# A change to a kernel

A Trainium2 kernel in raw Bass. Each change is traced through the code before it is run; then its result is given, and at the end why.

## The inputs

The reference program's inputs, by name, type and shape:

~~~text
x: float32 [8, 256, 128]
ctx_1024: float32 [8, 256, 128]
L0_attn_W_qkv: float32 [384, 128]
L0_attn_b_qkv: float32 [384]
L0_attn_W_out: float32 [128, 128]
L0_attn_b_out: float32 [128]
L0_xattn_Wq: float32 [128, 128]
L0_xattn_bq: float32 [128]
L0_xattn_Wk: float32 [128, 128]
L0_xattn_bk: float32 [128]
L0_xattn_Wv: float32 [128, 128]
L0_xattn_bv: float32 [128]
L0_ffn_scores: float32 [512, 8]
L0_ffn_expert_weights: float32 [512, 2]
L0_ffn_top_experts: int32 [512, 2]
L0_ffn_w1: float32 [128, 1024]
L0_ffn_w2: float32 [1024, 128]
L1_attn_W_qkv: float32 [384, 128]
L1_attn_b_qkv: float32 [384]
L1_xattn_Wq: float32 [128, 128]
L1_xattn_bq: float32 [128]
L1_xattn_Wk: float32 [128, 128]
L1_xattn_bk: float32 [128]
L1_xattn_Wv: float32 [128, 128]
L1_xattn_bv: float32 [128]
L1_xattn_Wo: float32 [128, 128]
L1_xattn_bo: float32 [128]
L1_ffn_routing_token: float32 [128]
L1_ffn_gamma_l: float32 [128]
L1_ffn_w1_l: float32 [64, 128]
L1_ffn_b1_l: float32 [64]
L1_ffn_w2_l: float32 [128, 64]
L1_ffn_b2_l: float32 [128]
L1_ffn_gamma_h: float32 [128]
L1_ffn_w1_h: float32 [512, 128]
L1_ffn_b1_h: float32 [512]
L1_ffn_w2_h: float32 [128, 512]
L1_ffn_b2_h: float32 [128]
~~~

## The kernel

This version passes the check below. Parts that the changes do not touch are left out, as marked.

~~~python
import concourse.bass as bass
from concourse import mybir
from contextlib import ExitStack
import numpy as np
fp32 = mybir.dt.float32
bf16 = mybir.dt.bfloat16
int32 = mybir.dt.int32
ALU = mybir.AluOpType
ACT = mybir.ActivationFunctionType
AX = mybir.AxisListType
B, S, D = 8, 256, 128
P = 128
NT = S // P
H, DH = 16, 8
HP = H // 2
ROWS = P // 2
MAXROW = ROWS - 2
UW = DH + 1
# ... lines 19 to 23 left out
L = 4
FT = 4
NF = 8
# ... lines 27 to 33 left out
RANKED = 5
# ... lines 35 to 44 stand in the diff
        def sb(name, shape, dt=fp32):
# ... lines 46 to 50 left out
        x_all = sb("x_all", [P, B * NT, D])
        ctxT = sb("ctxT", [P, B * S])
        ident = sb("ident", [P, P])
        ident_bf = sb("ident_bf", [P, P], bf16)
        minus_half = sb("minus_half", [P, FT])
        one_rows = sb("one_rows", [2, S], bf16)
        w_att = sb("w_att", [P, L, 4, D])
        b_qkv = sb("b_qkv", [P, L, 3])
        bv_cols = sb("bv_cols", [P, 2, P])
        b_vo = sb("b_vo", [P, L, 2, D])
# ... lines 61 to 65 left out
        qkf = sb("qkf", [P, 2, 2, S])
        rest = sb("rest", [P, 2, S])
        parts = sb("parts", [P, 2, 2, 3, S], bf16)
        stack = sb("stack", [P, 3, 2, HP, S], bf16)
# ... lines 70 to 72 left out
        negmax = sb("negmax", [P, 2, NT, H], bf16)
        maxrow = sb("maxrow", [DH, 2, 2, S], bf16)
# ... lines 75 to 78 left out
        oT = sb("oT", [P, 2, S])
        k_ctx = sb("k_ctx", [P, B * S])
        v_ctx = sb("v_ctx", [P, B, NT, D])
        v_one = sb("v_one", [P, 2, NT, D])
# ... lines 83 to 85 left out
        probT1 = sb("probT1", [P, 2, NT * S])
# ... lines 87 to 92 left out
        f_xn = sb("f_xn", [P, FT, D])
        f_xnT = sb("f_xnT", [P, FT * P])
        f_hT = probT[:, :, :, :].rearrange("p h t q -> p (h t q)").rearrange("p (f q) -> p f q", f=NF)
        f_w1 = sb("f_w1", [P, NF, P])
        f_w2 = sb("f_w2", [P, NF, D])
        f_ew = sb("f_ew", [P, FT, 2])
        f_wsum = sb("f_wsum", [P, FT])
# ... lines 100 to 144 left out
        s1_ps = [ps(f"s1_ps{i}", [P, NT, S]) for i in range(3)]
        s2_ps = [ps(f"s2_ps{i}", [P, NT, S]) for i in range(2)]
        pv_ps = [ps("pv_ps", [P, 2, S]), s1_ps[2]]
# ... lines 148 to 153 stand in the diff
        kv_psum, kv_copied, v_ctx_ready = sem("kv_psum"), sem("kv_copied"), sem("v_ctx_ready")
# ... lines 155 to 159 left out
        xnT_psum, xnT_ready, qk_psum, qk_ready = sem("xnT_psum"), sem("xnT_ready"), sem("qk_psum"), sem("qk_ready")
        part1_ready, rest_ready, parts_ready = sem("part1_ready"), sem("rest_ready"), sem("parts_ready")
        v_psum, v_ready = sem("v_psum"), sem("v_ready")
        bv_ready, fold_psum, bias_folded = sem("bv_ready"), sem("fold_psum"), sem("bias_folded")
        stacked, first_keys = [sem(f"stacked{i}") for i in range(3)], sem("first_keys")
        s1_psum, max_ready, maxT_psum, maxT_ready = sem("s1_psum"), sem("max_ready"), sem("maxT_psum"), sem("maxT_ready")
# ... lines 166 to 169 left out
        biased, x_ready = sem("biased"), sem("x_ready")
        causal_step = sem("causal_step")
        sc_psum, mask_step, negmax1_ready, bias_ready, prob_ready = (
            sem("sc_psum"), sem("mask_step"), sem("negmax1_ready"), sem("bias_ready"), sem("prob_ready"))
        probT_psum, probT_ready, o1_psum, inv1_ready, x_mid = (
            sem("probT_psum"), sem("probT_ready"), sem("o1_psum"), sem("inv1_ready"), sem("x_mid"))
        f_in, f_stats_ready, f_mv_ready, f_rstd_ready, f_xn_ready = (
            sem("f_in"), sem("f_stats_ready"), sem("f_mv_ready"), sem("f_rstd_ready"), sem("f_xn_ready"))
        f_xnT_psum, f_xnT_ready, f_h_psum, f_h_ready, f_y_psum, f_wsum_ready, f_x = (
            sem("f_xnT_psum"), sem("f_xnT_ready"), sem("f_h_psum"), sem("f_h_ready"), sem("f_y_psum"), sem("f_wsum_ready"), sem("f_x"))
# ... lines 180 to 193 left out
        def wait_stacked(eng, n):
            if n == 0:
                eng.wait_ge(first_keys, STACKED // 2)
# ... lines 197 to 202 stand in the diff
            if lo == B and lo + AHEAD_C <= i + 3 < lo + B:
# ... lines 204 to 229 stand in the diff
        def max_head(h):
# ... lines 231 to 236 stand in the diff
            return (prep_ps, out_ps2)[b % 2][:, 0, :].rearrange("p (t d) -> p t d", d=D)
        def split(eng, m):
            n, u = m, m % 2
            eng.wait_ge(qk_ready, 2 * item(m) + 2)
            if m >= 1:
                eng.wait_ge(parts_ready, m)
            if m >= 2:
                wait_stacked(eng, m - 2)
            eng.tensor_copy(parts[:, u, :, 0, :], qkf[:, u]).then_inc(part1_ready, 1)
            eng.wait_ge(part1_ready, n + 1)
            eng.tensor_tensor(rest[:, :, :], qkf[:, u], parts[:, u, :, 0, :], ALU.subtract).then_inc(rest_ready, 1)
            eng.tensor_tensor(parts[:, u, :, 1, :], qkf[:, u], parts[:, u, :, 0, :], ALU.subtract).then_inc(rest_ready, 1)
            eng.wait_ge(rest_ready, 2 * n + 2)
            eng.tensor_tensor(parts[:, u, :, 2, :], rest[:, :, :], parts[:, u, :, 1, :], ALU.subtract).then_inc(parts_ready, 1)
            eng.wait_ge(parts_ready, n + 1)
        @block.sync
        def _(sp):
            def load_x(c):
                tiles = slice(4 * c, 4 * c + 4)
# ... lines 256 to 310 left out
        def _(pool):
# ... lines 312 to 325 left out
            def rstd_step_(n):
                u = n % 2
                pool.wait_ge(mv_ready, NT * (n + 1))
                pool.tensor_scalar(rstd[:, u, :], mv[:, u, :, 1], EPS, None, ALU.add).then_inc(rstd_step, 1)
                pool.wait_ge(rstd_step, n + 1)
# ... lines 331 to 337 stand in the diff
                pool.tensor_tensor(x2, x2, b_vo[:, l, 1:2, :].broadcast_to([P, NT, D]), ALU.add).then_inc(biased, 1)
# ... lines 339 to 388 left out
            def f_rstd_step():
                pool.wait_ge(f_mv_ready, FT)
                pool.tensor_scalar(f_rstd[:, :], f_mv[:, :, 1], EPS, None, ALU.add).then_inc(f_rstd_ready, 1)
                pool.wait_ge(f_rstd_ready, 1)
                pool.tensor_tensor(f_rstd[:, :], f_rstd[:, :], minus_half[:, :], ALU.pow).then_inc(f_rstd_ready, 1)
# ... lines 394 to 402 stand in the diff
                        rstd_step_(0)
# ... lines 404 to 431 left out
        def _(act):
            def exps(n, h):
# ... lines 434 to 437 left out
                act.activation(probT[:, c % 8], s2_ps[c % 2][:, :, :], ACT.Exp, scale=DH ** -0.5).then_inc(exp_ready, 1)
            def xnT_copy(n):
# ... lines 440 to 446 stand in the diff
                act.activation(xnT[:, n % 2, :], bank[:, 0, :], ACT.Copy).then_inc(xnT_ready, 1)
# ... lines 448 to 462 stand in the diff
                               bias=b_qkv[:, 1, 1:2]).then_inc(kv_copied, 1)
                act.activation(v_ctx[:, b].rearrange("p t d -> p (t d)"), s2_ps[b % 2][:, 1, :], ACT.Copy).then_inc(kv_copied, 1)
            def max_copy(n, hf):
# ... lines 466 to 472 stand in the diff
                act.dma_start(max_rows(s3, 0)[:, HP // 2 * hf:HP // 2 * (hf + 1), :], maxrow[:, u, hf, :]).then_inc(max_in[s3][hf], 16)
            def u_copy(n):
                act.wait_ge(pv_psum, NG * n + NG)
                if n >= 2:
                    act.wait_ge(u_psum, n - 1)
                act.activation(uT[:, n % 2], pv_ps[0][:, :, :], ACT.Copy).then_inc(uT_ready, 1)
# ... lines 479 to 501 left out
            def oT_copy(n):
                act.wait_ge(oT_psum, n + 1)
                if n >= 2:
# ... lines 505 to 521 stand in the diff
                act.activation(probT1[:, r % 2, 0:w], s2_ps[r % 2][:, :, :].rearrange("p t q -> p (t q)")[:, 0:w],
# ... lines 523 to 529 stand in the diff
                    act.activation(f_hT[:, f, :], s2_ps[f % 2][:, :, :].rearrange("p t q -> p (t q)"),
                                   ACT.Gelu_apprx_tanh).then_inc(f_h_ready, 1)
# ... lines 532 to 535 left out
            load_ctx(0)
# ... lines 537 to 579 stand in the diff
                        for _ in range(KV_AT.get(i, ()).count(h)):
# ... lines 581 to 627 left out
        def _(dve):
            dve.memset(one_rows[:, :], 1.0).then_inc(ones_ready, 1)
            def prepare_v_aug(slots, count):
                dve.memset(v_aug[:, slots].rearrange("p s t h d -> p (s t h d)"), 0.0).then_inc(v_aug_ready, 1)
                dve.wait_ge(v_aug_ready, count + 1)
# ... lines 633 to 649 stand in the diff
                    dve.wait_ge(stats_ready, NT * n + k + 1)
# ... lines 651 to 667 left out
            def fold_bias(e):
# ... lines 669 to 671 left out
                dve.tensor_tensor(b_out, bank, b_out, ALU.add).then_inc(bias_folded, 1)
            def row_max(n, h):
                c = H * n + h
# ... lines 675 to 681 stand in the diff
                dve.wait_ge(u_psum, n + 1)
# ... lines 683 to 690 left out
            def residual(n):
                dve.wait_ge(y_psum, n + 1)
                dve.wait_ge(biased, n + 1)
# ... lines 694 to 715 stand in the diff
                                      negate=True).then_inc(negmax1_ready, 1)
# ... lines 717 to 720 left out
                if r >= 2:
                    dve.wait_ge(prob_ready, NT * (r - 1))
# ... lines 723 to 729 stand in the diff
                dve.wait_ge(o1_psum, r + 1)
                for k in range(NT):
                    i = dve.scalar_tensor_tensor(out=x_all[:, first + k, :], in0=out_ps[:, k * D:(k + 1) * D],
                                                 scalar=den_inv1[:, r % 2, k:k + 1], in1=x_all[:, first + k, :],
# ... lines 734 to 740 stand in the diff
                for k in range(FT):
                    dve.bn_aggr(f_mv[:, k, :], f_stats[:, k, :]).then_inc(f_mv_ready, 1)
            def f_apply():
                dve.wait_ge(f_rstd_ready, 2)
                for k in range(FT):
                    dve.tensor_scalar(f_xn[:, k, :], x_all[:, k, :], f_mv[:, k, 0:1], f_rstd[:, k:k + 1],
                                      ALU.subtract, ALU.mult).then_inc(f_xn_ready, 1)
                dve.wait_ge(f_in, 48)
                dve.tensor_tensor(f_wsum[:, :], f_ew[:, :, 0], f_ew[:, :, 1], ALU.add).then_inc(f_wsum_ready, 1)
# ... lines 750 to 757 stand in the diff
                for k in range(NT):
                    dve.bn_stats(z_stats[:, b % 2, k, :], x_all[:, last_tiles(b).start + k, :]).then_inc(z_stats_ready, 1)
# ... lines 760 to 797 left out
# ... lines 798 to 828 stand in the diff
                    for h in range(H):
                        ln = x if lo else i + 3
                        if h == at(lo, 0, 1) and ln is not None and ln != 1:
                            ln_stats(ln)
                            if ln == 0:
# ... lines 834 to 839 stand in the diff
# ... lines 840 to 945 left out
        def _(pe):
            pe.wait_ge(pool_const, 4)
            def xn_transpose(n):
# ... lines 949 to 951 left out
                for k in range(NT):
# ... lines 953 to 959 stand in the diff
                i = pe.matmul(prep_ps[:, 0, :], w_att[:, l, 0, :], xnT[:, u, :], start=True, stop=True)
# ... lines 961 to 965 left out
            def kv_project(b):
# ... lines 967 to 972 left out
                first = S * b
                pe.matmul(s2_ps[b % 2][:, 0, :], w_att[:, 1, 1, :], ctxT[:, first:first + S], start=True, stop=True)
                for k in range(NT):
                    i = pe.matmul(s2_ps[b % 2][:, 1, k * D:(k + 1) * D], ctxT[:, first + k * P:first + (k + 1) * P], w_att[:, 1, 2, :],
# ... lines 977 to 983 stand in the diff
                    i = pe.matmul(bank[:, 0, k * D:(k + 1) * D], src, w_att[:, l, 2, :], start=True, stop=True)
                i.then_inc(v_psum, 1)
            def fold_matmul(e):
                bank = (out_ps[:, 0:D], prep_ps[:, 0, 0:D])[e]
                pe.wait_ge(bv_ready, 2)
                pe.matmul(bank, bv_cols[:, e, :], w_att[:, (0, 3)[e], 3, :], start=True, stop=True).then_inc(fold_psum, 1)
# ... lines 990 to 996 stand in the diff
                rows = slice(ROWS * (h % 2), ROWS * (h % 2) + MAXROW + 1)
                i = pe.matmul(s2_ps[c % 2][:, k, :], stack[rows, s3, 1, h // 2, k * P:(k + 1) * P], stack[rows, s3, 0, h // 2, :],
# ... lines 999 to 1001 left out
            def scores_for_max(n, h, k):
# ... lines 1003 to 1009 stand in the diff
            def both_scores(n, h, second, first):
                c, d = H * n + h, H * (n + 1) + h
# ... lines 1012 to 1042 left out
            def u_transpose(n):
# ... lines 1044 to 1049 stand in the diff
                        i = pe.transpose(out_ps[:, c:c + P], uT[:, n % 2, hf, k * P:(k + 1) * P], ident[:, :])
# ... lines 1051 to 1056 left out
            def xr_transpose(b):
                pe.wait_ge(xr_ready, b + 1)
                for k in range(NT):
                    i = pe.transpose(prep_ps[:, 0, k * P:(k + 1) * P], xr[:, b % 2, k, :], ident[:, :])
                i.then_inc(xrT_psum, 1)
# ... lines 1062 to 1068 stand in the diff
                pe.wait_ge(s_tok_ready, b + 1)
                if b == 0:
                    pe.wait_ge(max_ready, 2 * H * B)
# ... lines 1072 to 1081 left out
            def up(q, chunks=range(NC)):
                for f in chunks:
                    c = NC * q + f
                    if c >= 2:
# ... lines 1086 to 1106 stand in the diff
                bank = s2_ps[r % 2][:, :, :].rearrange("p t q -> p (t q)")
                for q, k, c in prob_tiles(n):
# ... lines 1109 to 1223 stand in the diff
                            prep_free = (maxT_ready, 2 * i + 2)
# ... lines 1225 to 1244 left out
                        if h == 10 and has(i + 1, lo):
                            if prep_free:
                                pe.wait_ge(*prep_free)
                            max_transpose(i + 1, 0)
                            prep_free = (maxT_ready, 2 * (i + 1) + 1)
# ... lines 1250 to 1256 stand in the diff
                            prep_free = (v_ready, v_count(x))
# ... lines 1258 to 1369 left out
~~~

## The check

Each version is built for the chip and then run in the instruction-level simulator with its race detector on. The run must end, and the outputs must be finite and agree with the reference within bounds. A version can fail by a data race, a semaphore race, a deadlock, NaN or inf, wrong values, a read of memory that it has not written, or a refusal by the build. The simulator fills memory that was never written with NaN and refuses most reads of bytes that still belong to an earlier tile. The race detector takes semaphore waits and drains, with what follows from them, as order. Queue order serves between TensorE's matmuls and transposes, except in the row-tile case below; on another engine it does not order a compute instruction's write after an earlier compute instruction's read, whatever the distance. It also counts as data races, when nothing orders them, two engines on one PSUM bank and 32-partition quadrant, reads included; two matmuls from different row tiles of one tiling mode into one bank and quadrant; and two Pool instructions in which different Q7 cores both read or both write the same 16 partitions, the cores being counted from each operand's start partition. A wait on an engine's compute instruction covers its earlier compute instructions. Most reads of SBUF or PSUM bytes last written under another tensor's name are refused, padding included.

## Change 1, to the kernel above

~~~diff
--- before.py
+++ after.py
@@ -35,10 +35,20 @@
 TOP = 80.0
 LN2 = float(np.log(2.0))
 KV_AT = {-2: (15, 15, 15), -1: (1, 4, 7, 10, 13)}
-FIRST = (0, 1, B)
+FIRST = (0, 1, B, B + 1, B + 2)
 AHEAD = 2
 AHEAD_C = 3
 SELF = (0, 2)
+CROSS, CAUSAL, LAST = 1, 2, 3
+MIDDLE = ((CROSS, 2), (CROSS, 0), (CROSS, 1), (CROSS, 3), (CROSS, 4), (CAUSAL, 2), (CROSS, 5), (CROSS, 6), (CROSS, 7), (CAUSAL, 3),
+          (LAST, 2), (CAUSAL, 4), (CAUSAL, 5), (CAUSAL, 6), (LAST, 3), (CAUSAL, 7), (LAST, 4), (CAUSAL, 0), (CAUSAL, 1))
+WORK = tuple((0, b) for b in range(B)) + MIDDLE + tuple((LAST, b) for b in (5, 6, 7, 0, 1))
+MID_END = B + len(MIDDLE)
+IS_MID = tuple(l in (CROSS, CAUSAL) for l, b in WORK)
+LAST_AT = tuple(n for n in range(len(WORK)) if WORK[n][0] == LAST)
+FFN_STEP = B + 11
+PEEK = {FFN_STEP: 8, FFN_STEP + 1: 2, FFN_STEP + 2: 2, FFN_STEP + 3: 2, FFN_STEP + 4: 2}
+PEEKED = FFN_STEP + 5
 def build(nc, t):
     ctx = ExitStack()
     with ctx:
@@ -148,6 +158,7 @@
         prep_ps = ps("prep_ps", [P, 2, S])
         out_ps = ps("out_ps", [P, 512])
         prep_bf = prep_ps[:, :, :].bitcast(bf16)
+        peek_bf = s1_ps[2][:, :, :].bitcast(bf16)
         x_in = [sem(f"x_in{i}") for i in range(4)]
         w_in, w_cross_in, w_rest_in, b_rest_in = sem("w_in"), sem("w_cross_in"), sem("w_rest_in"), sem("b_rest_in")
         ctx_in = [sem(f"ctx_in{i}") for i in range(2)]
@@ -197,6 +208,14 @@
             eng.wait_ge(stacked[n % 3], STACKED * (n // 3 + 1) - (STACKED // 2 if n % 3 == 0 else 0))
         def has(n, lo):
             return lo <= n < lo + B
+        def layer(n):
+            return WORK[n][0]
+        def batch(n):
+            return WORK[n][1]
+        def place_of(l, b):
+            return WORK.index((l, b))
+        def mid(n):
+            return sum(IS_MID[:n])
         def prepared(i, lo):
             if lo == 0 and i + 3 < B + AHEAD:
                 return i + 3
@@ -204,26 +223,28 @@
                 return item(i + 3)
             return None
         def v_count(n):
-            return n + 1 if n < B else max(B, n + 1 - B)
+            return sum(l != CROSS for l, b in WORK[:n + 1])
         def in_middle(n):
-            return B + AHEAD <= n < 3 * B + AHEAD_C
+            return B + AHEAD <= n < MID_END
         def ahead(i, d):
-            return [n for n in (i + d, i + d + 1) if n - i == d + (n >= 3 * B) and in_middle(n)]
-        FFN_STEP = B + 5
+            return [i + d] if in_middle(i + d) else []
         def at(lo, first, second):
             return second if lo else first
         def steps_of(lo):
-            return range(-3, B) if lo == 0 else range(B - 1, 2 * B)
+            return range(-3, B) if lo == 0 else range(B, 2 * B)
         def item(m):
-            return m if m < B else m + 2 * B
-        def batch(n):
-            return n % B if n < 2 * B else (n + FT // NT) % B
+            return m if m < B else LAST_AT[m - B]
         def tiles(n):
             return slice(NT * batch(n), NT * batch(n) + NT)
         def last_tiles(b):
-            return tiles(3 * B + b)
+            return tiles(LAST_AT[b])
         def many(n):
-            return n if n < B else n - 2 * B
+            return n if n < B else B + LAST_AT.index(n)
+        def first_bank(c):
+            return s1_ps[2] if H * B <= c < H * (B + 1) else s1_ps[c % 3]
+        def peeks(i):
+            first = sum(count for step, count in PEEK.items() if step < i)
+            return range(first, first + PEEK.get(i, 0))
         out_ps2 = out_ps[:, :].rearrange("p (t q) -> p t q", q=S)
         def max_column(h):
             return h // 8 * 8 + h % 2 * 4 + h // 2 % 4
@@ -231,6 +252,12 @@
             return h ^ 1
         def up_bank(c):
             return (s1_ps if c < NC else s2_ps)[c % 2][:, :, :].rearrange("p t q -> p (t q)")
+        def max_bank(n, hf):
+            return (peek_bf if n == B else prep_bf)[0:DH, hf if n == B else 0, :]
+        def experts_down(i):
+            return range(2 * (i - FFN_STEP) - 2, 2 * (i - FFN_STEP)) if 0 < i - FFN_STEP <= FT // 2 else range(0)
+        def expert_bank(k):
+            return out_ps[:, S + D * (k % 2):S + D * (k % 2 + 1)]
         def heavy_bank(b):
             return s1_ps[b % 2][:, 0, :].rearrange("p (t d) -> p t d", d=D)
         def light_bank(b):
@@ -331,7 +358,7 @@
                 pool.tensor_tensor(rstd[:, u, :], rstd[:, u, :], minus_half[:, 0:NT], ALU.pow).then_inc(rstd_ready, 1)
             def add_bias(m):
                 n = item(m)
-                l = n // B
+                l = layer(n)
                 pool.wait_ge(bias_folded, 1 if l == 0 else 2)
                 pool.wait_ge(xn_ready, n + 1)
                 x2 = x_all[:, tiles(n), :]
@@ -394,9 +421,9 @@
             for lo in MANY:
                 if lo == B:
                     mask_of_ranks()
-                    for n in range(B, 3 * B + AHEAD_C):
+                    for n in range(B, MID_END):
                         rstd_step_(n)
-                        if n == B + 6:
+                        if n == FFN_STEP:
                             f_rstd_step()
                 for n in range(lo, lo + B):
                     if n == 0:
@@ -440,7 +467,7 @@
                 bank = pv_ps[0] if in_middle(n) else prep_ps
                 act.wait_ge(xnT_psum, n + 1)
                 if n >= 2:
-                    if (n - 2) // B == 1:
+                    if layer(n - 2) == CROSS:
                         act.wait_ge(qk_psum, n - 1)
                     else:
                         act.wait_ge(v_psum, v_count(n - 2))
@@ -448,15 +475,15 @@
             def qk_copy(n):
                 act.wait_ge(qk_psum, n + 1)
                 if n >= 2:
-                    if B <= n - 2 < 3 * B:
-                        act.wait_ge(sc_psum, n - 2 - B + 1)
+                    if IS_MID[n - 2]:
+                        act.wait_ge(sc_psum, mid(n - 2) + 1)
                     else:
                         act.wait_ge(parts_ready, many(n - 2) + 1)
                 if n == 0:
                     act.wait_ge(w_in, 48)
-                for a in range(1 if n // B == 1 else 2):
+                for a in range(1 if layer(n) == CROSS else 2):
                     act.activation(qkf[:, n % 2, a, :], prep_ps[:, a, :], ACT.Identity,
-                                   bias=b_qkv[:, n // B, a:a + 1]).then_inc(qk_ready, 2 if n // B == 1 else 1)
+                                   bias=b_qkv[:, layer(n), a:a + 1]).then_inc(qk_ready, 2 if layer(n) == CROSS else 1)
             def kv_copy(b):
                 act.wait_ge(kv_psum, b + 1)
                 act.activation(k_ctx[:, S * b:S * b + S], s2_ps[b % 2][:, 0, :], ACT.Identity,
@@ -466,7 +493,7 @@
                 act.wait_ge(maxT_psum, 2 * n + hf + 1)
                 if n >= 2:
                     act.wait_ge(max_in[(n - 2) % 3][hf], 16 * ((n - 2) // 3 + 1))
-                act.activation(maxrow[:, n % 2, hf, :], prep_bf[0:DH, 0, 0:S], ACT.Copy).then_inc(maxT_ready, 1)
+                act.activation(maxrow[:, n % 2, hf, :], max_bank(n, hf)[:, 0:S], ACT.Copy).then_inc(maxT_ready, 1)
             def place_max(n, hf):
                 u, s3 = n % 2, n % 3
                 act.wait_ge(maxT_ready, 2 * n + hf + 1)
@@ -505,17 +532,17 @@
                     act.wait_ge(y_psum, n - 1)
                 act.activation(oT[:, n % 2, :], out_ps[:, 0:S], ACT.Copy).then_inc(oT_ready, 1)
             def softmax_exps(n):
-                r = n - B
+                r = mid(n)
                 act.wait_ge(bias_ready, r + 1)
                 if r >= 2:
                     act.wait_ge(probT_psum, r - 1)
                 for k in range(NT):
-                    w = P if n >= 2 * B and k == 0 else S
+                    w = P if layer(n) == CAUSAL and k == 0 else S
                     act.activation(prob[:, r % 2, k, 0:w], s1_ps[r % 2][:, k, 0:w], ACT.Exp, bias=negbias[:, r % 2, k:k + 1],
                                    scale=D ** -0.5, accum_out=den[:, r % 2, k:k + 1]).then_inc(prob_ready, 1)
             def probT_copy(n):
-                r = n - B
-                w = 3 * P if n >= 2 * B else 4 * P
+                r = mid(n)
+                w = 3 * P if layer(n) == CAUSAL else 4 * P
                 act.wait_ge(probT_psum, r + 1)
                 if r >= 2:
                     act.wait_ge(o1_psum, r - 1)
@@ -523,7 +550,7 @@
                                ACT.Copy).then_inc(probT_ready, 1)
             def f_xnT_copy():
                 act.wait_ge(f_xnT_psum, 1)
-                act.activation(f_xnT[:, :], prep_ps[:, :, :].rearrange("p t q -> p (t q)"), ACT.Copy).then_inc(f_xnT_ready, 1)
+                act.activation(f_xnT[:, :], pv_ps[1][:, :, :].rearrange("p t q -> p (t q)"), ACT.Copy).then_inc(f_xnT_ready, 1)
             def expert_gelus(first, end):
                 for f in range(first, end):
                     act.wait_ge(f_h_psum, f + 1)
@@ -537,43 +564,40 @@
             load_ctx(1)
             for lo in MANY:
                 if lo == B:
-                    for i in range(B, 3 * B + 1):
-                        expert = i == FFN_STEP
-                        if expert:
+                    for i in range(B, MID_END):
+                        if i > B and IS_MID[i - 1]:
                             probT_copy(i - 1)
+                        if i == B:
+                            u_copy(B - 1)
+                        if i == FFN_STEP:
+                            f_xnT_copy()
+                        for n in ahead(i, 1):
+                            qk_copy(n)
+                        if IS_MID[i]:
                             softmax_exps(i)
-                            f_xnT_copy()
-                            expert_gelus(0, 4)
-                            for n in ahead(i, 1):
-                                qk_copy(n)
-                            expert_gelus(4, 6)
-                            for n in ahead(i, 2):
-                                xnT_copy(n)
-                            expert_gelus(6, NF)
-                        else:
-                            if B <= i - 1 < 3 * B:
-                                probT_copy(i - 1)
-                            if i == B:
-                                u_copy(B - 1)
-                            for n in ahead(i, 1):
-                                qk_copy(n)
-                            if i < 3 * B:
-                                softmax_exps(i)
-                            for n in ahead(i, 2):
-                                xnT_copy(n)
-                            if i == B:
-                                oT_copy(B - 1)
+                        for n in ahead(i, 2):
+                            xnT_copy(n)
+                        if i == B:
+                            oT_copy(B - 1)
+                        if i == FFN_STEP:
+                            expert_gelus(0, NF)
+                        if i == PEEKED:
+                            for hf in range(2):
+                                max_copy(B, hf)
+                                place_max(B, hf)
                 kv_done = 0 if lo == 0 else B
                 for i in steps_of(lo):
                     x = prepared(i, lo)
                     for h in range(H):
                         if has(i, lo):
                             exps(i, h)
+                        if (i, h) == (B, 0):
+                            probT_copy(MID_END - 1)
                         if h == 1 and has(i - 1, lo):
                             u_copy(i - 1)
-                        if h == 3 and has(i, lo):
+                        if h == 3 and has(i, lo) and i != B:
                             max_copy(i, 1)
-                        if h == 4 and has(i, lo):
+                        if h == 4 and has(i, lo) and i != B:
                             place_max(i, 1)
                         if h == 3 and x is not None:
                             xnT_copy(x)
@@ -633,17 +657,17 @@
                 dve.memset(v_aug[:, slots, :, :, DH:DH + 1].rearrange("p s t h d -> p (s t h) d"), 1.0).then_inc(v_aug_ready, 1)
             prepare_v_aug(slice(0, 2), 0)
             def ln_stats(n):
-                u, l = n % 2, n // B
+                u, l = n % 2, layer(n)
                 if l == 0 and n % 2 == 0:
                     dve.wait_ge(x_in[n // 2], 16)
-                if l == 1:
-                    dve.wait_ge(x_ready, n - B + 1)
-                if l == 2:
-                    dve.wait_ge(x_mid, batch(n) + 1)
+                if l == CROSS:
+                    dve.wait_ge(x_ready, batch(n) + 1)
+                if l == CAUSAL:
+                    dve.wait_ge(x_mid, mid(place_of(CROSS, batch(n))) + 1)
                     if batch(n) < FT // NT:
                         dve.wait_ge(f_x, FT)
-                if l == 3:
-                    dve.wait_ge(x_mid, n - 2 * B + 1)
+                if l == LAST:
+                    dve.wait_ge(x_mid, mid(place_of(CAUSAL, batch(n))) + 1)
                 for k in range(NT):
                     dve.bn_stats(stats[:, u, k, :], x_all[:, tiles(n).start + k, :]).then_inc(stats_ready, 1)
                 for k in range(NT):
@@ -675,7 +699,7 @@
                 dve.wait_ge(s1_psum, c + 1)
                 if h == 0 and n >= 2:
                     dve.wait_ge(maxT_psum, 2 * (n - 1))
-                dve.tensor_reduce(negmax[:, n % 2, :, max_column(max_head(h))], s1_ps[c % 3][:, :, :], axis=AX.X, op=ALU.max,
+                dve.tensor_reduce(negmax[:, n % 2, :, max_column(max_head(h))], first_bank(c)[:, :, :], axis=AX.X, op=ALU.max,
                                   negate=True).then_inc(max_ready, 1)
             def normalise(n):
                 u = n % 2
@@ -694,22 +718,22 @@
                 x2 = x_all[:, tiles(item(n)), :]
                 dve.tensor_tensor(x2, out_ps[:, 0:S].rearrange("p (t d) -> p t d", d=D), x2, ALU.add).then_inc(x_ready, 1)
             def v_copy_one(n):
-                r = n - B
+                r = mid(n)
                 dve.wait_ge(v_psum, v_count(n))
                 if r >= 2:
                     dve.wait_ge(o1_psum, r - 1)
                 bank = pv_ps[1] if in_middle(n) else prep_ps
                 dve.tensor_tensor(v_one[:, r % 2], bank[:, 0, :].rearrange("p (t d) -> p t d", d=D),
-                                  b_vo[:, n // B, 0:1, :].broadcast_to([P, NT, D]), ALU.add).then_inc(v_ready, 1)
+                                  b_vo[:, layer(n), 0:1, :].broadcast_to([P, NT, D]), ALU.add).then_inc(v_ready, 1)
             def softmax_bias(n):
-                r = n - B
+                r = mid(n)
                 sc = s1_ps[r % 2]
                 dve.wait_ge(sc_psum, r + 1)
-                if n >= 2 * B:
+                if layer(n) == CAUSAL:
                     for k in range(NT):
                         dve.tensor_tensor(sc[:, k, k * P:(k + 1) * P], sc[:, k, k * P:(k + 1) * P], causal[:, :],
                                           ALU.add).then_inc(mask_step, 1)
-                    dve.wait_ge(mask_step, NT * (n - 2 * B + 1))
+                    dve.wait_ge(mask_step, NT * sum(l == CAUSAL for l, b in WORK[:n + 1]))
                     dve.tensor_reduce(negbias_raw[:, r % 2, 0:1], sc[:, 0, 0:P], axis=AX.X, op=ALU.max,
                                       negate=True).then_inc(negmax1_ready, 1)
                     dve.tensor_reduce(negbias_raw[:, r % 2, 1:2], sc[:, 1, :], axis=AX.X, op=ALU.max,
@@ -723,7 +747,7 @@
                 dve.tensor_scalar(negbias[:, r % 2, :], negbias_raw[:, r % 2, :], D ** -0.5, None,
                                   ALU.mult).then_inc(bias_ready, 1)
             def residual_one(n):
-                r, first = n - B, tiles(n).start
+                r, first = mid(n), tiles(n).start
                 dve.wait_ge(prob_ready, NT * (r + 1))
                 dve.reciprocal(den_inv1[:, r % 2, :], den[:, r % 2, :]).then_inc(inv1_ready, 1)
                 dve.wait_ge(inv1_ready, r + 1)
@@ -734,7 +758,7 @@
                                                  op0=ALU.mult, op1=ALU.add)
                 i.then_inc(x_mid, 1)
             def f_norm_stats():
-                dve.wait_ge(x_mid, FT // NT)
+                dve.wait_ge(x_mid, max(mid(place_of(CROSS, b)) for b in range(FT // NT)) + 1)
                 for k in range(FT):
                     dve.bn_stats(f_stats[:, k, :], x_all[:, k, :]).then_inc(f_stats_ready, 1)
                 dve.wait_ge(f_stats_ready, FT)
@@ -750,8 +774,8 @@
             def f_residual(k):
                 if k == 0:
                     dve.wait_ge(f_wsum_ready, 1)
-                dve.wait_ge(f_y_psum, k + 1)
-                dve.scalar_tensor_tensor(out=x_all[:, k, :], in0=out_ps[:, S:S + D], scalar=f_wsum[:, k:k + 1],
+                dve.wait_ge(f_y_psum, k // 2 * 2 + 2)
+                dve.scalar_tensor_tensor(out=x_all[:, k, :], in0=expert_bank(k), scalar=f_wsum[:, k:k + 1],
                                          in1=x_all[:, k, :], op0=ALU.mult, op1=ALU.add).then_inc(f_x, 1)
             def z_norm_stats(b):
                 dve.wait_ge(x_ready, B + b + 1)
@@ -798,31 +822,40 @@
             for lo in MANY:
                 if lo == B:
                     fold_gamma()
-                    for i in range(B, 3 * B + 1):
+                    for i in range(B, MID_END):
                         if i == B:
                             normalise(B - 1)
-                        if B <= i < 3 * B:
+                        if IS_MID[i]:
                             softmax_bias(i)
+                        if i != FFN_STEP:
+                            for h in peeks(i)[:1]:
+                                row_max(B, h)
                         for n in ahead(i, 3):
                             ln_stats(n)
-                        if B <= i - 1 < 3 * B:
+                        for k in experts_down(i):
+                            f_residual(k)
+                        if i > B and IS_MID[i - 1]:
                             residual_one(i - 1)
-                        if 0 < i - FFN_STEP <= FT:
-                            f_residual(i - FFN_STEP - 1)
                         for n in ahead(i, 1):
-                            if 2 * B <= n < 3 * B:
+                            if layer(n) == CAUSAL:
                                 v_copy_one(n)
-                            elif n >= 3 * B:
+                            elif layer(n) == LAST:
                                 if many(n) in FIRST:
                                     split(dve, many(n))
                                 v_copy_ahead(many(n))
                         for n in ahead(i, 3):
                             ln_apply(n)
+                        if i == FFN_STEP:
+                            for h in peeks(i):
+                                row_max(B, h)
+                        else:
+                            for h in peeks(i)[1:]:
+                                row_max(B, h)
                         if i == B:
                             residual(B - 1)
-                        if i == B + 3:
+                        if i == FFN_STEP - 3:
                             f_norm_stats()
-                        if i == B + 4:
+                        if i == FFN_STEP - 2:
                             f_apply()
                 for i in steps_of(lo):
                     x = prepared(i, lo)
@@ -834,6 +867,8 @@
                                 ln_stats(1)
                         if has(i + 1, lo):
                             row_max(i + 1, h)
+                        if (i, h) == (B, 0):
+                            residual_one(MID_END - 1)
                         if h == 2 and ln is not None and ln != 1:
                             ln_apply(ln)
                             if ln == 0:
@@ -953,7 +988,7 @@
                     i = pe.transpose(bank[:, 0, k * P:(k + 1) * P], xn[:, u, k, :], ident[:, :])
                 i.then_inc(xnT_psum, 1)
             def qk_project(n):
-                u, l = n % 2, n // B
+                u, l = n % 2, layer(n)
                 pe.wait_ge(xnT_ready, n + 1)
                 if n == 0:
                     pe.wait_ge(w_in, 48)
@@ -977,7 +1012,7 @@
                                   start=True, stop=True)
                 i.then_inc(kv_psum, 1)
             def v_project(n):
-                u, l = n % 2, n // B
+                u, l = n % 2, layer(n)
                 bank = pv_ps[1] if in_middle(n) else prep_ps
                 for k in range(NT):
                     src = xnT[:, u, k * P:(k + 1) * P] if l in SELF else ctxT[:, S * batch(n) + k * P:S * batch(n) + (k + 1) * P]
@@ -990,7 +1025,7 @@
             def max_transpose(n, hf):
                 pe.wait_ge(max_ready, H * n + 8 * hf + 8)
                 for k in range(NT):
-                    i = pe.transpose(prep_bf[0:DH, 0, k * P:(k + 1) * P], negmax[:, n % 2, k, 8 * hf:8 * hf + 8], ident_bf[:, :])
+                    i = pe.transpose(max_bank(n, hf)[:, k * P:(k + 1) * P], negmax[:, n % 2, k, 8 * hf:8 * hf + 8], ident_bf[:, :])
                 i.then_inc(maxT_psum, 1)
             def scores(n, h, k):
                 c, s3 = H * n + h, n % 3
@@ -1003,7 +1038,7 @@
                 c, s3 = H * n + h, n % 3
                 p, hp = max_head(h) % 2, h // 2
                 rows = slice(ROWS * p, ROWS * p + MAXROW)
-                i = pe.matmul(s1_ps[c % 3][:, k, :], stack[rows, s3, 0, hp, k * P:(k + 1) * P], stack[rows, s3, 1, hp, :],
+                i = pe.matmul(first_bank(c)[:, k, :], stack[rows, s3, 0, hp, k * P:(k + 1) * P], stack[rows, s3, 1, hp, :],
                               start=True, stop=True)
                 if k == NT - 1:
                     i.then_inc(s1_psum, 1)
@@ -1044,6 +1079,8 @@
                 pe.wait_ge(uT_ready, n + 1)
                 if n >= 1:
                     pe.wait_ge(x_ready, n)
+                if n == B:
+                    pe.wait_ge(x_mid, 2 * B)
                 for k in range(NT):
                     for hf in range(2):
                         c = (2 * k + hf) * P
@@ -1062,7 +1099,7 @@
             def out_project(n):
                 pe.wait_ge(oT_ready, n + 1)
                 for k in range(NT):
-                    i = pe.matmul(out_ps[:, k * D:(k + 1) * D], oT[:, n % 2, k * P:(k + 1) * P], w_att[:, item(n) // B, 3, :],
+                    i = pe.matmul(out_ps[:, k * D:(k + 1) * D], oT[:, n % 2, k * P:(k + 1) * P], w_att[:, layer(item(n)), 3, :],
                                   start=True, stop=True)
                 i.then_inc(y_psum, 1)
             def spread_scores(b):
@@ -1086,21 +1123,29 @@
                         pe.wait_ge(d_h_ready, c - 1)
                     pe.matmul(up_bank(c), d_w1[:, f, :], xrT[:, 2 * S * q:2 * S * (q + 1)],
                               start=True, stop=True).then_inc(d_h_psum, 1)
+            def peek_scores(h):
+                c = H * B + h
+                if h == 0:
+                    wait_stacked(pe, B)
+                if h >= 1:
+                    pe.wait_ge(max_ready, c)
+                for k in range(NT):
+                    scores_for_max(B, h, k)
             def scores_one(n):
-                r, u = n - B, n % 2
+                r, u = mid(n), n % 2
                 pe.wait_ge(qk_ready, 2 * n + 2)
                 if r >= 2:
                     pe.wait_ge(prob_ready, NT * (r - 1))
                 for k in range(NT):
-                    w = P if n >= 2 * B and k == 0 else S
-                    keys = k_ctx[:, S * batch(n):S * batch(n) + S] if n < 2 * B else qkf[:, u, 1, 0:w]
+                    w = P if layer(n) == CAUSAL and k == 0 else S
+                    keys = k_ctx[:, S * batch(n):S * batch(n) + S] if layer(n) == CROSS else qkf[:, u, 1, 0:w]
                     i = pe.matmul(s1_ps[r % 2][:, k, 0:w], qkf[:, u, 0, k * P:(k + 1) * P], keys, start=True, stop=True)
                 i.then_inc(sc_psum, 1)
             def prob_tiles(n):
-                tiles = [(0, 0), (1, 0), (1, 1)] if n >= 2 * B else [(0, 0), (1, 0), (1, 1), (0, 1)]
+                tiles = [(0, 0), (1, 0), (1, 1)] if layer(n) == CAUSAL else [(0, 0), (1, 0), (1, 1), (0, 1)]
                 return [(q, k, c * P) for c, (q, k) in enumerate(tiles)]
             def prob_transpose(n):
-                r = n - B
+                r = mid(n)
                 pe.wait_ge(prob_ready, NT * (r + 1))
                 if r >= 2:
                     pe.wait_ge(probT_ready, r - 1)
@@ -1109,115 +1154,134 @@
                     i = pe.transpose(bank[:, c:c + P], prob[:, r % 2, q, k * P:(k + 1) * P], ident[:, :])
                 i.then_inc(probT_psum, 1)
             def weighted_sum_one(n):
-                r = n - B
+                r = mid(n)
                 pe.wait_ge(probT_ready, r + 1)
-                if n < 2 * B:
-                    pe.wait_ge(v_ctx_ready, r + 1)
+                if layer(n) == CROSS:
+                    pe.wait_ge(v_ctx_ready, batch(n) + 1)
                 else:
                     pe.wait_ge(v_ready, v_count(n))
                 if r >= 1:
                     pe.wait_ge(x_mid, r)
-                if FFN_STEP < n <= FFN_STEP + FT:
-                    pe.wait_ge(f_x, n - FFN_STEP)
+                for k in experts_down(n + 1)[1:]:
+                    pe.wait_ge(f_x, k + 1)
                 for q in range(NT):
                     tiles = sorted((k, c) for q2, k, c in prob_tiles(n) if q2 == q)
                     for k, c in tiles:
-                        i = pe.matmul(out_ps[:, q * D:(q + 1) * D], probT1[:, r % 2, c:c + P], v_ctx[:, batch(n), k, :] if n < 2 * B else v_one[:, r % 2, k, :],
+                        i = pe.matmul(out_ps[:, q * D:(q + 1) * D], probT1[:, r % 2, c:c + P], v_ctx[:, batch(n), k, :] if layer(n) == CROSS else v_one[:, r % 2, k, :],
                                       start=(k == 0), stop=(k == tiles[-1][0]))
                 i.then_inc(o1_psum, 1)
             def expert_transpose():
                 pe.wait_ge(f_xn_ready, FT)
-                pe.wait_ge(qk_ready, 2 * (FFN_STEP + 1))
+                pe.wait_ge(v_ready, v_count(FFN_STEP))
                 for k in range(FT):
-                    i = pe.transpose(prep_ps[:, k // 2, (k % 2) * P:(k % 2 + 1) * P], f_xn[:, k, :], ident[:, :])
+                    i = pe.transpose(pv_ps[1][:, k // 2, (k % 2) * P:(k % 2 + 1) * P], f_xn[:, k, :], ident[:, :])
                 i.then_inc(f_xnT_psum, 1)
-                pe.wait_ge(f_xnT_ready, 1)
+            def expert_ready():
                 pe.wait_ge(f_in, 48)
-                pe.wait_ge(probT_ready, FFN_STEP - B)
+                pe.wait_ge(probT_ready, mid(FFN_STEP))
             def expert_up(f):
                 if f >= 2:
                     pe.wait_ge(f_h_ready, f - 1)
                 pe.matmul(s2_ps[f % 2][:, :, :].rearrange("p t q -> p (t q)"), f_w1[:, f, :], f_xnT[:, :],
                           start=True, stop=True).then_inc(f_h_psum, 1)
-            def expert_down(k, n):
-                pe.wait_ge(x_mid, n - B)
-                if k >= 1:
-                    pe.wait_ge(f_x, k)
+            def expert_down(k, done):
+                if k % 2 == 0:
+                    pe.wait_ge(x_mid, done)
+                if k >= 2:
+                    pe.wait_ge(f_x, k - 1)
                 for f in range(NF):
-                    i = pe.matmul(out_ps[:, S:S + D], f_hT[:, f, k * P:(k + 1) * P], f_w2[:, f, :],
+                    i = pe.matmul(expert_bank(k), f_hT[:, f, k * P:(k + 1) * P], f_w2[:, f, :],
                                   start=(f == 0), stop=(f == NF - 1))
-                i.then_inc(f_y_psum, 1)
+                if k % 2:
+                    i.then_inc(f_y_psum, 2)
             for lo in MANY:
                 if lo == B:
-                    for i in range(B, 3 * B + 1):
+                    for i in range(B, MID_END):
                         if i == B:
                             weighted_sum(B - 1, 3)
                             pe.wait_ge(max_ready, H * B)
-                        expert = i == FFN_STEP
                         if i == B + 1:
                             pe.wait_ge(x_ready, B)
-                        if B <= i < 3 * B:
+                        if IS_MID[i]:
                             scores_one(i)
-                        if expert:
+                        if i == FFN_STEP:
                             expert_transpose()
-                            expert_up(0)
-                            expert_up(1)
                         if i == B:
                             u_transpose(B - 1)
-                        if expert:
-                            expert_up(2)
-                            expert_up(3)
                         for n in ahead(i, 1):
                             pe.wait_ge(qk_ready, 2 * n)
                             qk_project(n)
-                        if expert:
-                            expert_up(4)
-                            expert_up(5)
+                        if i != FFN_STEP:
+                            for h in peeks(i)[:1]:
+                                pe.wait_ge(v_ready, v_count(i))
+                                peek_scores(h)
                         for n in ahead(i, 2):
                             pe.wait_ge(xnT_ready, n)
                             xn_transpose(n)
                         if i == B:
                             pe.wait_ge(exp_ready, H * B)
-                        if expert:
-                            expert_up(6)
-                            expert_up(7)
-                        if 0 < i - FFN_STEP <= FT:
-                            expert_down(i - FFN_STEP - 1, i - 1)
-                        if B <= i - 1 < 3 * B:
+                        for k in experts_down(i):
+                            expert_down(k, mid(i - 1))
+                        if i == FFN_STEP:
+                            pe.wait_ge(f_xnT_ready, 1)
+                        if i == PEEKED:
+                            pe.wait_ge(v_ready, v_count(i))
+                            pe.wait_ge(max_ready, H * (B + 1))
+                            for hf in range(2):
+                                max_transpose(B, hf)
+                        if i > B and IS_MID[i - 1]:
                             weighted_sum_one(i - 1)
                         for n in ahead(i, 1):
-                            if n >= 2 * B:
+                            if layer(n) != CROSS:
                                 pe.wait_ge(v_ready, v_count(n - 1))
+                                if i != FFN_STEP and len(peeks(i)):
+                                    pe.wait_ge(max_ready, H * B + peeks(i)[0] + 1)
+                                if i == PEEKED:
+                                    pe.wait_ge(maxT_ready, 2 * B + 2)
                                 v_project(n)
-                        if expert:
+                        if i == FFN_STEP:
+                            expert_ready()
+                            for f in range(NF):
+                                expert_up(f)
+                                if f == 1:
+                                    pe.wait_ge(v_ready, v_count(i + 1))
+                                if f >= 1:
+                                    peek_scores(f - 1)
+                            peek_scores(NF - 1)
                             pe.wait_ge(f_h_ready, NF)
-                        if B <= i < 3 * B:
+                        else:
+                            for h in peeks(i)[1:]:
+                                for n in ahead(i, 1):
+                                    pe.wait_ge(v_ready, v_count(n))
+                                peek_scores(h)
+                        if IS_MID[i] and i != MID_END - 1:
                             prob_transpose(i)
                         if i == B:
                             o_transpose(B - 1)
                             out_project(B - 1)
-                    pe.wait_ge(prob_ready, NT * 2 * B)
-                    pe.wait_ge(v_ready, v_count(3 * B + AHEAD_C - 1))
-                prep_free = (qk_ready, 2 * (3 * B + AHEAD_C)) if lo else None
+                prep_free = (qk_ready, 2 * MID_END) if lo else None
                 kv_done = 0 if lo == 0 else B
                 for i in steps_of(lo):
                     x = prepared(i, lo)
                     if i == B:
-                        pe.wait_ge(probT_ready, 2 * B)
-                        pe.wait_ge(xnT_ready, 3 * B + AHEAD_C)
-                        pe.wait_ge(v_ready, v_count(3 * B + AHEAD_C - 1))
-                        pe.wait_ge(x_mid, 2 * B)
+                        pe.wait_ge(probT_ready, 2 * B - 1)
+                        pe.wait_ge(prob_ready, NT * (2 * B - 1))
+                        pe.wait_ge(xnT_ready, MID_END)
+                        pe.wait_ge(v_ready, v_count(MID_END - 1))
                     if x == B:
                         pe.wait_ge(w_rest_in, 16)
                     for h in range(H):
                         if (i, h) == (0, 0):
                             pe.wait_ge(kv_copied, 2 * B)
                         both_scores(i, h, has(i, lo), has(i + 1, lo))
+                        if (i, h) == (B, 0):
+                            prob_transpose(MID_END - 1)
+                            weighted_sum_one(MID_END - 1)
                         if i == 2 * B - 1 and h % 3 == 2:
                             spread_scores(h // 3)
                         if h == 1 and has(i - 1, lo):
                             weighted_sum(i - 1, 3)
-                        if h == 3 and has(i, lo):
+                        if h == 3 and has(i, lo) and i != B:
                             if prep_free:
                                 pe.wait_ge(*prep_free)
                             max_transpose(i, 1)
@@ -1250,7 +1314,7 @@
                         for _ in range(KV_AT.get(i, ()).count(h)):
                             kv_project(kv_done)
                             kv_done += 1
-                        if h == 14 and x is not None and x // B != 1:
+                        if h == 14 and x is not None and layer(x) != CROSS:
                             if prep_free:
                                 pe.wait_ge(*prep_free)
                             v_project(x)
~~~

### Trace

1. Hunks, in order.
   - Constants: `FIRST` gains B+1 and B+2. `WORK`, `MID_END`, `LAST_AT`, `PEEK` and `PEEKED` are new.
   - `peek_bf` is a bf16 view of `s1_ps[2]`.
   - The helpers `layer`, `batch`, `mid`, `item`, `many`, `v_count`, `first_bank`, `max_bank` and `expert_bank` replace arithmetic on n.
   - Pool: `add_bias` layer, rstd range, `f_rstd_step` placement.
   - ACT: waits of `xnT_copy` and `qk_copy`, `max_copy` source, `f_xnT_copy` from `pv_ps[1]`, middle loop, last `probT_copy` moved into step B.
   - DVE: `ln_stats` waits, `first_bank` in `row_max`, `f_residual` pairs, peeked `row_max`, last `residual_one` moved.
   - PE: `max_transpose` destination, `u_transpose` wait, `peek_scores`, expert transpose bank, paired `expert_down`, middle loop, tail moved into step B.

2. Tables. Middle places are 8:(1,2), 9:(1,0), 10:(1,1), 11:(1,3), 12:(1,4), 13:(2,2), 14:(1,5), 15:(1,6), 16:(1,7), 17:(2,3), 18:(3,2), 19:(2,4), 20:(2,5), 21:(2,6), 22:(3,3), 23:(2,7), 24:(3,4), 25:(2,0), 26:(2,1). So `MID_END` = 27, `LAST_AT` = (18, 22, 24, 27, 28, 29, 30, 31), `FFN_STEP` = 19, `PEEKED` = 24 and mid(27) = 16. The peeks are 8 heads at step 19, then 2 at each of steps 20 to 23, which makes 16 heads.

3. Does the expert chain hang at step 19? DVE runs `f_norm_stats` at 16, waiting for x_mid 3 (places 9 and 10 have mid 1 and 2). Pool runs `rstd_step_(19)`, whose statistics come from DVE step 16, then `f_rstd_step`. `f_apply` at 17 therefore gets f_rstd_ready 2. PE transposes into `pv_ps[1]` after v_ready reaches v_count(19), and ACT copies it. `pe.wait_ge(f_xnT_ready, 1)` stands before `v_project(20)` rewrites that bank. Closed.

4. Does a peeked score overwrite `s1_ps[2]` too early? At 19, `peek_scores(0)` follows `pe.wait_ge(v_ready, v_count(i + 1))`, met by `v_copy_one(20)`, which DVE issues before its peek loop. Each later head waits `max_ready, c`, so the previous reduction has ended. At 20 the first peek waits v_ready for v_count(20). `v_project(21)` then waits max_ready 128 + 8 + 1 = 137, and the second peek waits v_ready for v_count(21). The alternation holds through step 23.

5. Expert pairs in `out_ps`: `expert_down(0)` and `expert_down(1)` run at step 20 after x_mid 10. f_y_psum rises by 2 only after k = 1, and `f_residual` waits for 2. `weighted_sum_one(19)` waits f_x 2, from `experts_down(20)[1:]`. At 21, x_mid 11 and then f_x 4 do the same. DVE and PE never meet in that bank.

6. Tail: before step B, PE waits probT_ready 15, prob_ready 30 and v_ready for place 26. Head 144 uses `s1_ps[0]`, last read by r = 14. r = 15 occupies `s1_ps[1]`, and `prob_transpose(26)` waits prob_ready 32 before head 145. It writes `s2_ps[1]`, and `weighted_sum_one(26)` waits probT_ready 16 before the scores of head 129. ACT copies probT after `exps(8, 0)`, which matches PE's order, so no cycle shows.

7. Slots indexed by m against slots indexed by n. `qk_copy` writes `qkf[:, n % 2, a, :]`, while the unchanged `split` has `n, u = m, m % 2` and reads `qkf[:, u]`. For m = 8, n = 18, both are 0. For m = 9, n = 22, the copy goes to slot 0 and the split reads slot 1, which holds place 21, (CAUSAL, 6). For m = 10, n = 24, both are 0, and 27 to 31 match m = 11 to 15. So batch 3 of the last layer gets the queries and keys of batch 6 in layer 2: finite and wrong.

8. Is that stale read also a race? The next writer of slot 1 is `qk_copy(23)`, which waits sc_psum 13 and qk_psum 24. PE reaches `qk_project(23)` after the second peek of step 21 has waited v_ready for v_count(22). The printed DVE loop places `split(dve, 9)` before `v_copy_ahead(9)`. The body of `v_copy_ahead` is left out, but if it raises v_ready as v_count requires, the split is covered. This fault would be values only.

9. Step 24, the peeked maxima. PE waits v_ready for v_count(24) and max_ready 144, then runs `for hf in range(2): max_transpose(B, hf)`. The body is `pe.wait_ge(max_ready, H * n + 8 * hf + 8)`, that is 136 and then 144, both already met, followed by two transposes and `i.then_inc(maxT_psum, 1)`. The destination is `peek_bf[0:DH, hf, 0:256]`. `s1_ps[2]` is [128, 2, 256] fp32, 2048 bytes per partition, so hf = 0 and hf = 1 are the two 1 KiB halves of one bank, on partitions 0 to 7, quadrant 0.

10. ACT at the same step: `max_copy(8, 0)` waits `maxT_psum, 2 * n + hf + 1` = 17, then max_in for n = 6, and reads `max_bank(8, 0)`. Value 17 is reached when the hf = 0 transposes end. Does anything hold the hf = 1 transposes until that read ends? The only wait on maxT_ready is `pe.wait_ge(maxT_ready, 2 * B + 2)`, placed before `v_project(25)`, after both transposes. ACT's wait for 17 does not cover hf = 1 either, since that needs 18. So a TensorE write and a ScalarE read of one bank and quadrant are unordered. The Trainium skill's PSUM page says such a pair collides even at disjoint columns and must be guarded by bank and quadrant. Separate halves do not help.

11. `place_max(8, 0)` waits only maxT_ready on ACT, and the other `max_transpose` calls wait `prep_free`, which is set after each of them to maxT_ready of its own half. The peeked pair has no such wait, so the place stays open.

12. Forecast: no deadlock or build refusal appears in the printed lines. Two faults stand. The bank conflict at step 24 is unordered on every schedule and is reported while the simulator runs. The wrong queries and keys of m = 9 would show only when the outputs are compared. The race should come first.

Verdict before the run: it fails with a data race (chance of passing: 3 in 100).

### Result

The version failed with a data race.

~~~text
PsumBankConflict: PSUM bank conflict (core 0): Activation READ(s1_ps2) and the earlier PE WRITE(s1_ps2) both use PSUM bank 2, partitions 0-31, and nothing orders them: the earlier instruction is PE instruction #1227 and engine Activation is only synchronized with PE instructions through #1225.
Prior Instruction I-5896 :  PE Matmult out=[dt.bfloat16@s1_ps2_set+640:[[1024, 8], [1, 128]]] in=[dt.bfloat16@ident_bf_sb_set:[[128, 128], [1, 128]], dt.bfloat16@negmax_sb_set+24:[[64, 128], [1, 8]]] start_tensor_calc=True stop_tensor_calc=True is_transpose=True tile_size=(128, 32) tile_position=(0, 0)  update:S[maxT_psum]++1
Current Instruction I-1658 : ACT Activation wait:S[max_in00]>=48 out=[dt.bfloat16@maxrow_sb_set:[[1024, 8], [1, 256]]] in=[dt.bfloat16@s1_ps2_set:[[1024, 8], [1, 256]], 0, 1, 0] func=ActivationFunctionType.Copy  update:S[maxT_ready]++1
~~~

## Trying a fix

Step 10 found it: PE #1227, at offset 640 = 512 + 128, is the last `hf = 1` transpose; ACT's `max_copy(8, 0)` is synchronized only through #1225. Between halves PE needs `maxT_ready` 17. Step 7's `qkf` slot slip in `split` is mended too.

~~~diff
--- before.py
+++ after.py
@@ -270,8 +270,9 @@
             if m >= 2:
                 wait_stacked(eng, m - 2)
-            eng.tensor_copy(parts[:, u, :, 0, :], qkf[:, u]).then_inc(part1_ready, 1)
+            qk = qkf[:, item(m) % 2]
+            eng.tensor_copy(parts[:, u, :, 0, :], qk).then_inc(part1_ready, 1)
             eng.wait_ge(part1_ready, n + 1)
-            eng.tensor_tensor(rest[:, :, :], qkf[:, u], parts[:, u, :, 0, :], ALU.subtract).then_inc(rest_ready, 1)
-            eng.tensor_tensor(parts[:, u, :, 1, :], qkf[:, u], parts[:, u, :, 0, :], ALU.subtract).then_inc(rest_ready, 1)
+            eng.tensor_tensor(rest[:, :, :], qk, parts[:, u, :, 0, :], ALU.subtract).then_inc(rest_ready, 1)
+            eng.tensor_tensor(parts[:, u, :, 1, :], qk, parts[:, u, :, 0, :], ALU.subtract).then_inc(rest_ready, 1)
             eng.wait_ge(rest_ready, 2 * n + 2)
             eng.tensor_tensor(parts[:, u, :, 2, :], rest[:, :, :], parts[:, u, :, 1, :], ALU.subtract).then_inc(parts_ready, 1)
@@ -1229,4 +1230,6 @@
                             pe.wait_ge(max_ready, H * (B + 1))
                             for hf in range(2):
+                                if hf:
+                                    pe.wait_ge(maxT_ready, 2 * B + 1)
                                 max_transpose(B, hf)
                         if i > B and IS_MID[i - 1]:
~~~

ACT raises `maxT_ready` to 17 after reading the first half, and its earlier work at step 24 needs only PE instructions already issued, so no cycle appears. For m = 9, `split` now reads slot 0, and `qk_copy(24)` waits `parts_ready` 10 before rewriting it. `parts` keeps its slot by m. The left-out body of `v_copy_ahead` and the tail after step 24, not yet run, are the remaining risk; passing is likely. Chance of passing: 80 in 100.

The patched version passed the check.

The run confirms that the patched lines pass together: no conflict was reported and the outputs agree; the patched version was not run on a chip. The wait for `maxT_ready` cures the bank fault. It gives up the overlap of the second transposes with ACT's first copy, which one shared bank does not allow; the peek stays. The `split` hunk follows from the parity of `item(m)`, but no run tested it alone.

## Why change 1 failed

The rule is one bank and quadrant whatever the columns, from the message, the stated check and the Trainium skill's PSUM page. That page has a TensorE write meeting a ScalarE read raise `PSUM_COLLISION` and mostly return wrong data, so a run on a chip would raise that error, mostly with wrong data, whenever the two overlap (not run). Before the change, `prep_bf` took the halves in turn, and the printed `max_transpose` calls waited on `prep_free`, which is set after each of them to `maxT_ready` of its own copy. Step 11 leaves out that the `v_project` at `h == 14` also waits on `prep_free`, which is then set to `v_ready`, so a second half may be held through that earlier wait.

The trace in hindsight. The forecast before the first run was right: step 10 decided it, on the bank and wait values set out in step 9. The part of step 8 on `v_copy_ahead` rests on a left-out body, as that step says.

The second fault, in step 7, had no run of its own: the failing version stopped before its outputs were compared, and the patched version mends both faults at once. With `qkf[:, item(m) % 2]`, m = 9 reads slot 0, which place 22 wrote.

To carry over. When two results that another engine reads, and that took turns with a wait between them, are moved into separate columns of one PSUM bank and quadrant, check that a wait keeps the read of the first apart from the writes of the second; the reader's wait for its own result alone does not.
